# A change to a kernel

A Trainium2 kernel in Tile for eight cores. Each change is traced through the code before it is run; then its result is given, and at the end why.

## The reference

~~~python
import numpy as np
import jax
import jax.numpy as jnp
def _softmax(x, axis=-1):
    return jax.nn.softmax(x, axis=axis)
def _gelu(x):
    return jax.nn.gelu(x, approximate=True)
def _silu(x):
    return jax.nn.silu(x)
def _sigmoid(x):
    return jax.nn.sigmoid(x)
def _layernorm(x, axis=-1, eps=1e-05):
    m = jnp.mean(x, axis=axis, keepdims=True)
    v = jnp.var(x, axis=axis, keepdims=True)
    return (x - m) / jnp.sqrt(v + eps)
def _scatter_add(tgt, idx, src, axis=0):
    return tgt.at[idx].add(src)
def _segment_sum(src, seg, n):
    return jax.ops.segment_sum(src, seg, n)
kernel_name = 'mk_prb_d1_jaxref_r8_dca872'
def setup_float32(seed: int=0):
    np.random.seed(seed)
    _w = jnp.asarray
    def _L0_attn_setup():
        import jax, jax.numpy as jnp
        import numpy as np
        EMB = 128
        HEADS = 16
        HEAD_SIZE = EMB // HEADS
        B, T = (2, 256)
        key = jax.random.key(0)
        k1, k2, k3 = jax.random.split(key, 3)
        x = jax.random.normal(k1, (B, T, EMB), dtype=jnp.float32)
        w_qkv = jax.random.normal(k2, (EMB, 3 * EMB), dtype=jnp.float32) * EMB ** (-0.5)
        w_proj = jax.random.normal(k3, (EMB, EMB), dtype=jnp.float32) * EMB ** (-0.5)
        b_proj = jnp.zeros((EMB,), dtype=jnp.float32)
        return {'x': x, 'w_qkv': w_qkv, 'w_proj': w_proj, 'b_proj': b_proj}
    _L0_attn_in = _L0_attn_setup()
    def _L0_ffn_setup():
        import jax, jax.numpy as jnp
        import numpy as np
        HIDDEN = 128
        INTER = 512
        N_EXPERTS = 8
        TOP_K = 2
        INIT_STD = 0.02
        key = jax.random.key(0)
        ks = jax.random.split(key, 6)
        x = jax.random.normal(ks[0], (2, 128, HIDDEN), dtype=jnp.float32)
        Wg = jax.random.normal(ks[1], (N_EXPERTS, HIDDEN), dtype=jnp.float32) * INIT_STD
        W1 = jax.random.normal(ks[2], (N_EXPERTS, HIDDEN, INTER), dtype=jnp.float32) * INIT_STD
        b1 = jnp.zeros((N_EXPERTS, INTER), dtype=jnp.float32)
        W2 = jax.random.normal(ks[3], (N_EXPERTS, INTER, HIDDEN), dtype=jnp.float32) * INIT_STD
        b2 = jnp.zeros((N_EXPERTS, HIDDEN), dtype=jnp.float32)
        return {'x': x, 'Wg': Wg, 'W1': W1, 'b1': b1, 'W2': W2, 'b2': b2}
    _L0_ffn_in = _L0_ffn_setup()
    _d = {'L0_attn_x': _L0_attn_in['x'], 'L0_attn_w_qkv': _L0_attn_in['w_qkv'], 'L0_attn_w_proj': _L0_attn_in['w_proj'], 'L0_attn_b_proj': _L0_attn_in['b_proj'], 'L0_ffn_Wg': _L0_ffn_in['Wg'], 'L0_ffn_W1': _L0_ffn_in['W1'], 'L0_ffn_b1': _L0_ffn_in['b1'], 'L0_ffn_W2': _L0_ffn_in['W2'], 'L0_ffn_b2': _L0_ffn_in['b2']}
    _x0 = _d['L0_attn_x']
    _d['L0_attn_x'] = jax.random.normal(jax.random.fold_in(jax.random.key(0), 1), (4, 1024, 128), dtype=_x0.dtype)
    del _x0
    return _d
def reference_float32(L0_attn_x, L0_attn_w_qkv, L0_attn_w_proj, L0_attn_b_proj, L0_ffn_Wg, L0_ffn_W1, L0_ffn_b1, L0_ffn_W2, L0_ffn_b2):
    def _L0_attn_ref(x, w_qkv, w_proj, b_proj):
        import jax, jax.numpy as jnp
        import numpy as np
        EMB = 128
        HEADS = 16
        HEAD_SIZE = EMB // HEADS
        B, T = (2, 256)
        Bb, Tt, C = x.shape
        qkv = x @ w_qkv
        q, k, v = jnp.split(qkv, 3, axis=-1)
        q = q.reshape(Bb, Tt, HEADS, HEAD_SIZE).transpose(0, 2, 1, 3)
        k = k.reshape(Bb, Tt, HEADS, HEAD_SIZE).transpose(0, 2, 1, 3)
        v = v.reshape(Bb, Tt, HEADS, HEAD_SIZE).transpose(0, 2, 1, 3)
        scale = HEAD_SIZE ** (-0.5)
        wei = jnp.einsum('bhqd,bhkd->bhqk', q, k) * scale
        causal = jnp.tril(jnp.ones((Tt, Tt), dtype=bool))
        wei = jnp.where(causal, wei, -jnp.inf)
        wei = jax.nn.softmax(wei, axis=-1)
        out = jnp.einsum('bhqk,bhkd->bhqd', wei, v)
        out = out.transpose(0, 2, 1, 3).reshape(Bb, Tt, C)
        out = out @ w_proj + b_proj
        return out
    def _L0_ffn_ref(x, Wg, W1, b1, W2, b2):
        import jax, jax.numpy as jnp
        import numpy as np
        HIDDEN = 128
        INTER = 512
        N_EXPERTS = 8
        TOP_K = 2
        INIT_STD = 0.02
        orig_shape = x.shape
        xt = x.reshape(-1, HIDDEN)
        T = xt.shape[0]
        logits = xt @ Wg.T
        topk_logits, topk_idx = jax.lax.top_k(logits, TOP_K)
        w = jax.nn.softmax(topk_logits, axis=-1)
        rows = jnp.arange(T)[:, None]
        gates = jnp.zeros((T, N_EXPERTS), xt.dtype).at[rows, topk_idx].add(w)
        h = jnp.einsum('th,ehi->tei', xt, W1) + b1
        h = jax.nn.gelu(h, approximate=False)
        o = jnp.einsum('tei,eih->teh', h, W2) + b2
        y = jnp.einsum('te,teh->th', gates, o)
        return y.reshape(orig_shape)
    x = L0_attn_x
    xn = _layernorm(x, axis=-1)
    x = x + _L0_attn_ref(xn, L0_attn_w_qkv, L0_attn_w_proj, L0_attn_b_proj) + _L0_ffn_ref(xn, L0_ffn_Wg, L0_ffn_W1, L0_ffn_b1, L0_ffn_W2, L0_ffn_b2)
    return x
_drawn_inputs = setup_float32
def setup_float32(seed=0):
    import zlib
    import numpy as np
    out = dict(_drawn_inputs(seed))
    spreads = {'L0_attn_b_proj': (0.0, 0.1), 'L0_ffn_b1': (0.0, 0.483), 'L0_ffn_b2': (0.0, 0.1)}
    factors = {}
    for name, (base, spread) in spreads.items():
        noise = np.random.default_rng([zlib.crc32(name.encode()), seed]).standard_normal(out[name].shape)
        drawn = base * np.exp(spread * noise) if base else spread * noise
        out[name] = jnp.asarray(drawn.astype(out[name].dtype))
    for name, factor in factors.items():
        out[name] = (out[name] * factor).astype(out[name].dtype)
    return out
def setup_inputs():
    return {k: jnp.asarray(v).astype(jnp.bfloat16) for k, v in setup_float32(0).items()}
def reference(**inputs):
    out = reference_float32(**{k: v.astype(jnp.float32) for k, v in inputs.items()})
    return jax.tree.map(lambda v: v.astype(jnp.bfloat16), out)
~~~

## The kernel

This version passes the check below.

~~~python
import contextlib
import concourse.bass as bass
import concourse.tile as tile
from concourse import mybir
from concourse.masks import make_identity
BF = mybir.dt.bfloat16
F32 = mybir.dt.float32
I32 = mybir.dt.int32
ACTF = mybir.ActivationFunctionType
ALU = mybir.AluOpType
ET = mybir.EngineType
AX = mybir.AxisListType
PSUM = bass.MemoryType.PSUM
SCALE = 8 ** -0.5
BOUND = 70.0
CAP = 192
def input_shard_spec():
    return {"L0_attn_x": (("core_a", "core_b"), None, None)}
def kernel(tc, ins, outs):
    nc = tc.nc
    x = ins["L0_attn_x"]
    wqkv, wproj, bproj = ins["L0_attn_w_qkv"], ins["L0_attn_w_proj"], ins["L0_attn_b_proj"]
    Wg, W1, b1, W2, b2 = (ins["L0_ffn_" + k] for k in ("Wg", "W1", "b1", "W2", "b2"))
    out = outs[0]
    with contextlib.ExitStack() as st:
        cst = st.enter_context(tc.tile_pool(name="cst", bufs=1))
        pp = st.enter_context(tc.tile_pool(name="pp", bufs=4))
        sm = st.enter_context(tc.tile_pool(name="sm", bufs=2))
        psS = st.enter_context(tc.tile_pool(name="psS", bufs=2, space=PSUM))
        psA = st.enter_context(tc.tile_pool(name="psA", bufs=1, space=PSUM))
        def misc(shape, dt, name):
            return psA.tile(shape, dt, name=name, tag="misc")
        xin = cst.tile([128, 8, 128], BF, name="xin")
        xv = x[0].rearrange("(g j p) c -> g p j c", g=2, j=4)
        nc.sync.dma_start(out=xin[:, 0:2, :], in_=xv[0, :, 0:2, :])
        nc.scalar.dma_start(out=xin[:, 2:4, :], in_=xv[0, :, 2:4, :])
        wq = cst.tile([128, 384], BF, name="wq")
        nc.sync.dma_start(out=wq[:], in_=wqkv[:, :])
        nc.scalar.dma_start(out=xin[:, 4:8, :], in_=xv[1])
        wg = cst.tile([8, 128], BF, name="wg")
        nc.sync.dma_start(out=wg[:], in_=Wg[:, :])
        wp = cst.tile([128, 128], BF, name="wp")
        wpv = wproj.rearrange("(i jh r) c -> jh i r c", i=4, jh=2)
        for jh in range(2):
            nc.sync.dma_start(out=wp[64 * jh:64 * jh + 64, :], in_=wpv[jh])
        b2p = cst.tile([9, 128], BF, name="b2p")
        nc.sync.dma_start(out=b2p[0:8, :], in_=b2[:, :])
        nc.sync.dma_start(out=b2p[8:9, :], in_=bproj[:].unsqueeze(0))
        par_sp = nc.sync.partition_id() % 2
        xo = cst.tile([128, 4, 128], BF, name="xo")
        xov = x[0].rearrange("(c p two) d -> two p c d", p=128, two=2)
        nc.sync.dma_start(out=xo[:], in_=xov[bass.ds(par_sp, 1), :, :, :].squeeze(0))
        b1s = cst.tile([128, 512], BF, name="b1s")
        nc.gpsimd.memset(b1s[:].bitcast(F32), 0.0)
        nc.sync.dma_start(out=b1s[0:8, :], in_=b1[:, :])
        w1 = cst.tile([128, 8, 512], BF, name="w1")
        w2 = cst.tile([128, 8, 4, 128], BF, name="w2")
        for g in range(2):
            nc.sync.dma_start(out=w1[:, 4 * g:4 * g + 4, :], in_=W1[4 * g:4 * g + 4].rearrange("e h i -> h e i"))
            nc.sync.dma_start(out=w2[:, 4 * g:4 * g + 4], in_=W2[4 * g:4 * g + 4].rearrange("e (k p) h -> p e k h", p=128))
        regs = {}
        warm = cst.tile([128, 512], BF, name="warm")
        epst = cst.tile([128, 1], F32, name="epst")
        dmy = cst.tile([128, 1], F32, name="dmy")
        iot = cst.tile([128, 258], F32, name="iot")
        nc.gpsimd.iota(iot[:], pattern=[[1, 258]], base=0, channel_multiplier=-1, allow_small_or_imprecise_dtypes=True)
        ident = cst.tile([128, 128], BF, name="ident")
        msk = cst.tile([128, 64], BF, name="msk")
        ut = cst.tile([128, 128], BF, name="ut")
        def first():
            nc.vector.memset(warm[:], 0.0)
            regs["t"] = nc.tensor.partition_id() % 2
            wps = psA.tile([128, 512], F32, name="wps", tag="acc")
            for k in range(9):
                nc.tensor.matmul(wps[:], lhsT=warm[:, 0:128], rhs=warm[:], start=True, stop=True)
            nc.vector.memset(epst[:], 1e-5)
            nc.vector.memset(dmy[:], 0.0)
            regs["v"] = nc.vector.partition_id() % 2
            nc.vector.tensor_scalar(out=ident[:], in0=iot[:, 0:128], scalar1=0.0, scalar2=None, op0=ALU.is_equal)
            nc.vector.tensor_scalar(out=msk[:], in0=iot[:, 0:130].rearrange("p (q two) -> p two q", two=2)[:, bass.ds(regs["v"], 1), 0:64].squeeze(1),
                                    scalar1=0.0, scalar2=None, op0=ALU.is_ge)
        cm = cst.tile([128, 4, 4, 4, 8], BF, name="cm")
        nc.gpsimd.memset(cm[:].bitcast(F32), 0.0)
        for j in range(4):
            nc.gpsimd.memset(cm[:, j, :, j, :], 1.0)
        vz = cst.tile([128, 8, 8, 4, 16], BF, name="vz")
        def vz_fill(g):
            nc.gpsimd.memset(vz[:, 4 * g:4 * g + 4].bitcast(F32), 0.0)
            for kb in range(4 * g, 4 * g + 4):
                nc.gpsimd.memset(vz[:, kb, :, 1:3, 8:16], 1.0)
        wv = cst.tile([128, 8, 2, 8], BF, name="wv")
        for jl in range(2):
            nc.gpsimd.tensor_copy(out=wv[:, :, 1 - jl, :], in_=wq[:, 256:384].rearrange("c (a jl d) -> c a jl d", jl=2, d=8)[:, :, jl, :])
        vz_fill(0)
        ioe = cst.tile([128, 8], F32, name="ioe")
        nc.gpsimd.iota(ioe[:], pattern=[[1, 8]], base=0, channel_multiplier=0, allow_small_or_imprecise_dtypes=True)
        iop = cst.tile([128, 1], F32, name="iop")
        nc.gpsimd.iota(iop[:], pattern=[[1, 1]], base=0, channel_multiplier=1, allow_small_or_imprecise_dtypes=True)
        blk = cst.tile([128, 16], BF, name="blk")
        nc.gpsimd.memset(blk[:], 1.0)
        nc.gpsimd.affine_select(out=blk[:], in_=blk[:], pattern=[[-8, 16]], compare_op=ALU.is_ge, fill=0.0, base=0, channel_multiplier=1)
        nc.gpsimd.affine_select(out=blk[:], in_=blk[:], pattern=[[8, 16]], compare_op=ALU.is_ge, fill=0.0, base=7, channel_multiplier=-1)
        vz_fill(1)
        ios = cst.tile([128, CAP, 8], BF, name="ios")
        nc.gpsimd.iota(ios[:], pattern=[[1, CAP], [0, 8]], base=0, channel_multiplier=0, allow_small_or_imprecise_dtypes=True)
        ones = cst.tile([128, 128], BF, name="ones")
        nc.gpsimd.memset(ones[:], 1.0)
        iop2 = cst.tile([128, 1], F32, name="iop2")
        nc.gpsimd.iota(iop2[0:64, :], pattern=[[1, 1]], base=128, channel_multiplier=1, allow_small_or_imprecise_dtypes=True)
        nc.gpsimd.iota(iop2[64:128, :], pattern=[[1, 1]], base=128, channel_multiplier=1, allow_small_or_imprecise_dtypes=True)
        ohe = cst.tile([128, 8, CAP], BF, name="ohe")
        nc.gpsimd.memset(ohe[:], 1.0)
        nc.gpsimd.affine_select(out=ohe[:], in_=ohe[:], pattern=[[1, 8], [0, CAP]], compare_op=ALU.is_equal, fill=0.0, base=0, channel_multiplier=-1)
        wz = cst.tile([128, 4, 128], BF, name="wz")
        def make_wz():
            nc.vector.tensor_tensor(out=wz[:], in0=cm[:].rearrange("p j a b d -> p j (a b d)"),
                                    in1=wq[:, 0:128].unsqueeze(1).broadcast_to([128, 4, 128]), op=ALU.mult)
        stt = cst.tile([128, 8, 6], F32, name="stt")
        mv = cst.tile([128, 8, 2], F32, name="mv")
        rs = cst.tile([128, 8], F32, name="rs")
        nb = cst.tile([128, 8], F32, name="nb")
        xn = cst.tile([128, 8, 128], BF, name="xn")
        xnT = cst.tile([128, 2, 512], BF, name="xnT")
        kT = cst.tile([128, 1024], BF, name="kT")
        qz = cst.tile([128, 4, 512], BF, name="qz")
        MAGIC = float(0x5f3759df - 0x400000)
        def ln_stats(*js):
            for j in js:
                nc.vector.bn_stats(out=stt[:, j, :], in_=xin[:, j, :])
            for j in js:
                nc.vector.bn_aggr(out=mv[:, j, :], in_=stt[:, j, :])
        def ln_norm_first():
            sd = sm.tile([128, 4], F32, name="sd")
            nc.scalar.activation(out=sd[:], in_=mv[:, 0:4, 1], func=ACTF.Sqrt, bias=epst[:, 0:1])
            ln_stats(4)
            nc.vector.reciprocal(out=rs[:, 0:4], in_=sd[:])
            nc.vector.scalar_tensor_tensor(out=nb[:, 0:4], in0=mv[:, 0:4, 0], scalar=-1.0, in1=rs[:, 0:4], op0=ALU.mult, op1=ALU.mult)
            for j in (0, 2, 3):
                nc.vector.tensor_scalar(out=xn[:, j, :], in0=xin[:, j, :], scalar1=mv[:, j, 0:1], scalar2=rs[:, j:j + 1],
                                        op0=ALU.subtract, op1=ALU.mult)
            nc.scalar.activation(out=xn[:, 1, :], in_=xin[:, 1, :], func=ACTF.Identity, scale=rs[:, 1:2], bias=nb[:, 1:2])
            nc.scalar.activation(out=dmy[:], in_=dmy[:], func=ACTF.Exp)
        w4 = cst.tile([128, 4], F32, name="w4")
        si = cst.tile([128, 4], I32, name="si")
        y0 = cst.tile([128, 4], F32, name="y0")
        ya = cst.tile([128, 4], F32, name="ya")
        t4 = cst.tile([128, 4], F32, name="t4")
        def ln_seed():
            nc.vector.tensor_scalar(out=w4[:], in0=mv[:, 4:8, 1], scalar1=1e-5, scalar2=0.5, op0=ALU.add, op1=ALU.mult)
            nc.vector.tensor_scalar(out=si[:], in0=w4[:].bitcast(I32), scalar1=1, scalar2=None, op0=ALU.logical_shift_right)
            nc.vector.tensor_scalar(out=y0[:].bitcast(I32), in0=si[:], scalar1=-1.0, scalar2=MAGIC, op0=ALU.mult, op1=ALU.add)
        def ln_newton(it):
            y, o = (y0[:], ya[:]) if it == 0 else (ya[:], rs[:, 4:8])
            nc.vector.tensor_tensor(out=t4[:], in0=y, in1=y, op=ALU.mult)
            nc.vector.tensor_tensor(out=t4[:], in0=t4[:], in1=w4[:], op=ALU.mult)
            nc.vector.scalar_tensor_tensor(out=o, in0=t4[:], scalar=1.5, in1=y, op0=ALU.subtract, op1=ALU.mult)
        def ln_norm():
            for j in range(4, 8):
                nc.vector.tensor_scalar(out=xn[:, j, :], in0=xin[:, j, :], scalar1=mv[:, j, 0:1], scalar2=rs[:, j:j + 1],
                                        op0=ALU.subtract, op1=ALU.mult)
        def xn_transpose(g):
            tp = misc([128, 512], BF, "tp")
            for j in range(4):
                nc.tensor.transpose(tp[:, 128 * j:128 * j + 128], xn[:, 4 * g + j, :], ident[:])
            return tp
        def xn_evac(g, tp):
            nc.vector.tensor_copy(out=xnT[:, g], in_=tp[:])
        def all_cols(g):
            return xnT[:, g]
        def own_cols(g, par):
            return xnT[:, g].rearrange("c (n two) -> c two n", two=2)[:, bass.ds(par, 1)].squeeze(1)
        def qk(g):
            o = 512 * g
            pk = psS.tile([128, 3, 512], F32, name="pk", tag="S")
            nc.tensor.matmul(pk[:, 0, :], lhsT=wq[:, 128:256], rhs=all_cols(g), start=True, stop=True)
            for j in range(4):
                nc.tensor.matmul(pk[:, 1 + j // 2, 256 * (j % 2):256 * (j % 2) + 256], lhsT=wz[:, j, :], rhs=own_cols(g, regs["t"]), start=True, stop=True)
            return pk
        def qk_evac(g, pk):
            o = 512 * g
            nc.vector.tensor_copy(out=kT[:, o:o + 512], in_=pk[:, 0, :])
            for u in range(2):
                nc.scalar.copy(out=qz[:, 2 * u:2 * u + 2, 256 * g:256 * g + 256], in_=pk[:, 1 + u, :].rearrange("p (j n) -> p j n", j=2))
        def qk_late(g):
            o = 512 * g
            pk = misc([128, 512], F32, "pkl")
            nc.tensor.matmul(pk[:], lhsT=wq[:, 128:256], rhs=all_cols(g), start=True, stop=True)
            nc.vector.tensor_copy(out=kT[:, o:o + 512], in_=pk[:])
            for u in range(2):
                pk = misc([128, 2, 256], F32, "pkq")
                for j in range(2):
                    nc.tensor.matmul(pk[:, j, :], lhsT=wz[:, 2 * u + j, :], rhs=own_cols(g, regs["t"]), start=True, stop=True)
                nc.vector.tensor_copy(out=qz[:, 2 * u:2 * u + 2, 256 * g:256 * g + 256], in_=pk[:])
        def vv(g):
            o = 512 * g
            pv = misc([128, 4, 128], F32, "pv")
            for k in range(4):
                nc.tensor.matmul(pv[:, k, :], lhsT=all_cols(g)[:, 128 * k:128 * k + 128], rhs=wv[:].rearrange("c a s d -> c (a s d)"), start=True, stop=True)
            nc.vector.tensor_copy(out=vz[:, 4 * g:4 * g + 4, :, 1:3, 0:8].rearrange("p k a s d -> p (k a) s d"),
                                  in_=pv[:].rearrange("p k (a s d) -> p (k a) s d", s=2, d=8))
        xq = cst.tile([128, 512], BF, name="xq")
        gt = cst.tile([128, 4, 9], F32, name="gt")
        gT = cst.tile([9, 512], BF, name="gT")
        pm = cst.tile([128, 4, 8], BF, name="pm")
        sel = cst.tile([128, 4, 8], BF, name="sel")
        gb = cst.tile([128, 4, 9], BF, name="gb")
        cnt = cst.tile([1, 1], F32, name="cnt")
        D = [cst.tile([128, CAP, 8], BF, name="D%d" % c) for c in range(4)]
        xno = cst.tile([128, 4, 128], BF, name="xno")
        xg = cst.tile([128, 8, CAP], BF, name="xg")
        gbx = cst.tile([128, 8, 512], BF, name="gbx")
        grx = cst.tile([128, 4, 512], BF, name="grx")
        pT = cst.tile([8, 512], BF, name="pT")
        pb = cst.tile([128, 8, 512], BF, name="pb")
        pr = cst.tile([128, 4, 512], BF, name="pr")
        GT = cst.tile([128, 12, 512], BF, name="GT")
        osb = cst.tile([128, 12, 128], BF, name="osb")
        pdr = [nc.dram_tensor("slot_rows%d" % k, [8, 512], BF) for k in range(2)]
        unsafe = cst.tile([1, 1], I32, name="unsafe")
        def gating():
            for g in range(2):
                nc.vector.tensor_copy(out=xq[:, 256 * g:256 * g + 256], in_=own_cols(g, regs["v"]))
            wgT = cst.tile([128, 8], BF, name="wgT")
            tg = misc([128, 8], BF, "tg")
            nc.tensor.transpose(tg[:], wg[:], ident[0:8, 0:8])
            nc.vector.tensor_copy(out=wgT[:], in_=tg[:])
            pg = misc([128, 4, 8], F32, "pg")
            for c in range(4):
                nc.tensor.matmul(pg[:, c, :], lhsT=xq[:, 128 * c:128 * (c + 1)], rhs=wgT[:], start=True, stop=True)
            lg = cst.tile([128, 4, 8], F32, name="lg")
            nc.vector.tensor_copy(out=lg[:], in_=pg[:])
            mx = cst.tile([128, 4, 8], F32, name="mx")
            mi = cst.tile([128, 4, 8], mybir.dt.uint32, name="mi")
            for c in range(4):
                nc.vector.max(out=mx[:, c, :], in_=lg[:, c, :])
                nc.vector.max_index(out=mi[:, c, :], in_max=mx[:, c, :], in_values=lg[:, c, :])
            mif = cst.tile([128, 4, 2], F32, name="mif")
            nc.vector.tensor_copy(out=mif[:], in_=mi[:, :, 0:2])
            dl = cst.tile([128, 4], F32, name="dl")
            nc.vector.tensor_tensor(out=dl[:], in0=mx[:, :, 1], in1=mx[:, :, 0], op=ALU.subtract)
            ed = cst.tile([128, 4], F32, name="ed")
            nc.scalar.activation(out=ed[:], in_=dl[:], func=ACTF.Exp)
            wt = cst.tile([128, 4, 2], F32, name="wt")
            e1 = cst.tile([128, 4], F32, name="e1")
            nc.vector.tensor_scalar(out=e1[:], in0=ed[:], scalar1=1.0, scalar2=None, op0=ALU.add)
            nc.vector.reciprocal(out=wt[:, :, 0], in_=e1[:])
            nc.vector.tensor_tensor(out=wt[:, :, 1], in0=wt[:, :, 0], in1=ed[:], op=ALU.mult)
            nc.gpsimd.memset(gt[:], 1.0)
            oh = cst.tile([128, 2, 4, 8], F32, name="oh")
            og = cst.tile([128, 2, 4, 8], F32, name="og")
            for k in range(2):
                nc.vector.tensor_tensor(out=oh[:, k], in0=ioe[:].unsqueeze(1).broadcast_to([128, 4, 8]),
                                        in1=mif[:, :, k].unsqueeze(2).broadcast_to([128, 4, 8]), op=ALU.is_equal)
                nc.vector.tensor_tensor(out=og[:, k], in0=oh[:, k], in1=wt[:, :, k].unsqueeze(2).broadcast_to([128, 4, 8]), op=ALU.mult)
            nc.vector.tensor_tensor(out=gt[:, :, 0:8], in0=og[:, 0], in1=og[:, 1], op=ALU.add)
            nc.vector.tensor_copy(out=gb[:], in_=gt[:])
            tgt = misc([9, 512], BF, "tgt")
            for c in range(4):
                nc.tensor.transpose(tgt[:, 128 * c:128 * (c + 1)], gb[:, c, :], ident[:])
            nc.vector.tensor_copy(out=gT[:], in_=tgt[:])
            nc.vector.tensor_scalar(out=ut[:], in0=iot[:, 0:128], scalar1=0.0, scalar2=None, op0=ALU.is_ge)
            nc.vector.tensor_tensor(out=sel[:], in0=oh[:, 0], in1=oh[:, 1], op=ALU.add)
            pc = misc([128, 5, 8], F32, "pc")
            nc.tensor.matmul(pc[:, 0:4, :], lhsT=ut[:], rhs=sel[:], start=True, stop=False, skip_group_check=True)
            for c in range(4):
                nc.tensor.matmul(pc[:, c + 1:5, :], lhsT=ones[:], rhs=sel[:, c, :].unsqueeze(1).broadcast_to([128, 4 - c, 8]),
                                 start=False, stop=(c == 3), skip_group_check=True)
            pmf = cst.tile([128, 4, 8], F32, name="pmf")
            nc.vector.tensor_tensor(out=pmf[:], in0=pc[:, 0:4, :], in1=sel[:], op=ALU.mult)
            nc.vector.tensor_reduce(out=cnt[:], in_=pc[0:1, 4, :], axis=AX.X, op=ALU.max)
            nc.vector.tensor_scalar(out=pm[:], in0=pmf[:], scalar1=-1.0, scalar2=250.0, op0=ALU.add, op1=ALU.min)
        def dispatch():
            tpm = misc([8, 512], BF, "tpm")
            for c in range(4):
                nc.tensor.transpose(tpm[:, 128 * c:128 * (c + 1)], pm[:, c, :], ident[:])
            nc.vector.tensor_copy(out=pT[:], in_=tpm[:])
            for dr, src, full, half in ((pdr[0], pT[:], pb, pr), (pdr[1], gT[0:8, :], gbx, grx)):
                nc.sync.dma_start(out=dr[:, :], in_=src)
                nc.sync.dma_start(out=full[:], in_=dr[:, :].unsqueeze(0).broadcast_to([128, 8, 512]))
                prv = dr[:, :].rearrange("(u v) n -> v u n", v=2)
                for v in range(2):
                    nc.sync.dma_start(out=half[64 * v:64 * v + 64], in_=prv[v].unsqueeze(0).broadcast_to([64, 4, 512]))
            txo = misc([128, 4, 128], BF, "txo")
            for c in range(4):
                nc.tensor.transpose(txo[:, c, :], xq[:, 128 * c:128 * c + 128], ident[:])
            nc.vector.tensor_copy(out=xno[:], in_=txo[:])
            for c in range(4):
                nc.vector.tensor_tensor(out=D[c][:], in0=ios[:], in1=pm[:, c, :].unsqueeze(1).broadcast_to([128, CAP, 8]), op=ALU.is_equal)
        def dispatch_mm():
            for b in range(3):
                px = misc([128, 64, 8], F32, "px")
                for c in range(4):
                    nc.tensor.matmul(px[:], lhsT=xno[:, c, :], rhs=D[c][:, 64 * b:64 * b + 64, :], start=(c == 0), stop=(c == 3))
                nc.vector.tensor_copy(out=xg[:, :, 64 * b:64 * b + 64].rearrange("p e s -> p s e"), in_=px[:])
        def make_GT():
            nc.vector.tensor_scalar(out=GT[:, 0:8, :], in0=pb[:], scalar1=iop[:, 0:1], scalar2=None, op0=ALU.is_equal)
            nc.vector.tensor_scalar(out=GT[:, 8:12, :], in0=pr[:], scalar1=iop2[:, 0:1], scalar2=None, op0=ALU.is_equal)
        def gate_GT():
            nc.vector.tensor_tensor(out=GT[:, 0:8, :], in0=GT[:, 0:8, :], in1=gbx[:], op=ALU.mult)
            nc.vector.tensor_tensor(out=GT[:, 8:12, :], in0=GT[:, 8:12, :], in1=grx[:], op=ALU.mult)
        gel = [cst.tile([128, 4, CAP], BF, name="gel%d" % e) for e in range(8)]
        def up(e):
            ph = psS.tile([128, 3, 512], F32, name="ph", tag="S")
            for k in range(4):
                o = ph[:, k // 2, CAP * (k % 2):CAP * (k % 2) + CAP]
                nc.tensor.matmul(o, lhsT=b1s[:, 128 * k:128 * k + 128], rhs=ohe[:, e, :], start=True, stop=False)
                nc.tensor.matmul(o, lhsT=w1[:, e, 128 * k:128 * k + 128], rhs=xg[:, e, :], start=False, stop=True)
            return ph
        def gelu(e, ph):
            nc.scalar.activation(out=gel[e][:].rearrange("p (a b) s -> p a (b s)", b=2), in_=ph[:, 0:2, 0:2 * CAP], func=ACTF.Gelu)
        def down(q):
            po = misc([128, 4, 128], F32, "po")
            for a in range(4):
                t = 4 * q + a
                if t < 8:
                    for k in range(4):
                        nc.tensor.matmul(po[:, a, :], lhsT=gel[t][:, k, 0:128], rhs=w2[:, t, k, :], start=(k == 0), stop=(k == 3))
                else:
                    for v in range(2):
                        e = 2 * (t - 8) + v
                        for k in range(4):
                            nc.tensor.matmul(po[64 * v:64 * v + 64, a, :], lhsT=gel[e][:, k, 128:CAP], rhs=w2[:, e, k, :], start=(k == 0), stop=(k == 3),
                                             tile_position=(0, 64 * v))
            nc.vector.tensor_copy(out=osb[:, 4 * q:4 * q + 4, :], in_=po[:])
        def guard():
            am = cst.tile([128, 6], F32, name="am")
            qa = cst.tile([128, 512], BF, name="qa")
            kk = cst.tile([128, 1024], BF, name="kk")
            for g in range(2):
                nc.gpsimd.tensor_tensor(out=kk[:, 512 * g:512 * g + 512], in0=kT[:, 512 * g:512 * g + 512], in1=kT[:, 512 * g:512 * g + 512], op=ALU.mult)
            nc.gpsimd.tensor_tensor(out=qa[:], in0=qz[:, 0, :], in1=qz[:, 1, :], op=ALU.add)
            nc.gpsimd.tensor_tensor(out=qa[:], in0=qa[:], in1=qz[:, 2, :], op=ALU.add)
            nc.gpsimd.tensor_tensor(out=qa[:], in0=qa[:], in1=qz[:, 3, :], op=ALU.add)
            nc.gpsimd.tensor_tensor(out=qa[:], in0=qa[:], in1=qa[:], op=ALU.mult)
            for t, w in ((kk, 512), (qa, 256)):
                while w >= 64:
                    nc.vector.tensor_tensor(out=t[:, 0:w], in0=t[:, 0:w], in1=t[:, w:2 * w], op=ALU.max)
                    w //= 2
            nc.vector.tensor_reduce(out=am[:, 4:5], in_=kk[:, 0:64], axis=AX.X, op=ALU.max)
            nc.vector.tensor_reduce(out=am[:, 5:6], in_=qa[:, 0:64], axis=AX.X, op=ALU.max)
            qk1 = cst.tile([128, 1], BF, name="qk1")
            nc.vector.tensor_tensor(out=qk1[:], in0=am[:, 4:5], in1=am[:, 5:6], op=ALU.mult)
            ph = misc([1, 16], F32, "phb")
            nc.tensor.matmul(ph[:], lhsT=qk1[:], rhs=blk[:], start=True, stop=True)
            bm = cst.tile([1, 1], F32, name="bm")
            nc.vector.tensor_reduce(out=bm[:], in_=ph[:], axis=AX.X, op=ALU.max)
            ok = cst.tile([1, 2], F32, name="ok")
            nc.vector.tensor_scalar(out=ok[:, 0:1], in0=bm[:], scalar1=(BOUND / SCALE) ** 2 / 8 if BOUND > 0 else -1.0, scalar2=None, op0=ALU.is_le)
            nc.vector.tensor_scalar(out=ok[:, 1:2], in0=cnt[:], scalar1=CAP + 0.5, scalar2=None, op0=ALU.is_le)
            nc.vector.tensor_tensor(out=ok[:, 0:1], in0=ok[:, 0:1], in1=ok[:, 1:2], op=ALU.mult)
            nc.vector.tensor_scalar(out=unsafe[:], in0=ok[:, 0:1], scalar1=0.0, scalar2=None, op0=ALU.is_equal)
        SEG = [(0, 256), (256, 128), (384, 128)]
        def banks_of(sg):
            f = [([(i, j, k, 128 * k, 128) for k in range(4)], 512, None) for j in range(4) for i in range(4)]
            if sg == 0:
                return ([([(i, j, 3, 0, 64), (i, j, 1, 64, 192), (i, j, 0, 256, 256)], 512, "X") for j in range(4) for i in range(4)]
                        + [([(i, j, 2, 128 * j, 128) for j in range(4)], 512, "Y") for i in range(4)])
            if sg == 1:
                return f + [([(i, 2 * u + v, kb, 192 * v + col, w) for v in range(2) for (kb, col, w) in ((5, 0, 64), (4, 64, 128))], 384, "G")
                            for u in range(2) for i in range(4)]
            return f + [([(i, j, 7, 0, 64), (i, j, 6, 64, 128), (i, j, 4, 192, 128), (i, j, 5, 320, 128)], 448, "H") for j in range(4) for i in range(4)]
        def sets_of(sg):
            b = banks_of(sg)
            return [b[a:a + 3] for a in range(0, len(b), 3)]
        def do_S(sg, s):
            ps = psS.tile([128, 3, 512], F32, name="ps", tag="S")
            q1 = sum(SEG[sg])
            for k in range(max(len(l[0]) for l in s)):
                for b, l in enumerate(s):
                    if k < len(l[0]):
                        i, j, kb, col, n = l[0][k]
                        nc.tensor.matmul(ps[:, b, col:col + n], lhsT=kT[32 * i:32 * i + 32, 128 * kb:128 * kb + 128],
                                         rhs=qz[32 * i:32 * i + 32, j, q1 - n:q1], start=True, stop=True)
            return ps
        def runs(s):
            b = 0
            while b < len(s):
                e = b
                while e < len(s) and s[e][1:] == s[b][1:]:
                    e += 1
                yield b, e, s[b][1], s[b][2]
                b = e
        def do_exp(sg, s, ps):
            pt = pp.tile([128, 3, 512], BF, name="pt", tag="pt")
            widths = [l[1] for l in s]
            if len(set(widths)) == 1:
                nc.scalar.activation(out=pt[:, 0:len(s), 0:widths[0]], in_=ps[:, 0:len(s), 0:widths[0]], func=ACTF.Exp, scale=SCALE)
            else:
                for b, e, w, kind in runs(s):
                    nc.scalar.activation(out=pt[:, b:e, 0:w], in_=ps[:, b:e, 0:w], func=ACTF.Exp, scale=SCALE)
            for b, e, w, kind in runs(s):
                m = e - b
                if kind in ("X", "H"):
                    v = pt[:, b:e, 0:128].rearrange("p b (r q) -> p b r q", r=2)
                    nc.vector.tensor_tensor(out=v, in0=v, in1=msk[:].unsqueeze(1).unsqueeze(1).broadcast_to([128, m, 2, 64]), op=ALU.mult)
                if kind == "X":
                    v = pt[:, b:e, 256:320]
                    nc.vector.tensor_tensor(out=v, in0=v, in1=msk[:].unsqueeze(1).broadcast_to([128, m, 64]), op=ALU.mult)
                if kind == "G":
                    for r in range(2):
                        v = pt[:, b:e, 192 * r:192 * r + 128].rearrange("p b (r q) -> p b r q", r=2)
                        nc.vector.tensor_tensor(out=v, in0=v, in1=msk[:].unsqueeze(1).unsqueeze(1).broadcast_to([128, m, 2, 64]), op=ALU.mult)
                if kind == "Y":
                    v = pt[:, b:e, :].rearrange("p b (r q) -> p (b r) q", r=4)[:, :, 0:64]
                    nc.vector.tensor_tensor(out=v, in0=v, in1=msk[:].unsqueeze(1).broadcast_to([128, 4 * m, 64]), op=ALU.mult)
            return pt
        started = set()
        def do_PV(sg, s, pt, acc):
            nq = SEG[sg][1]
            for k in range(max(len(l[0]) for l in s)):
                for b, l in enumerate(s):
                    if k < len(l[0]):
                        i, j, kb, col, n = l[0][k]
                        jh, sl = j // 2, 1 - j % 2
                        first = (sg, i) not in started
                        started.add((sg, i))
                        nc.tensor.matmul(acc[32 * i:32 * i + 32, nq * jh + nq - n:nq * jh + nq],
                                         lhsT=vz[:, kb, 2 * i + jh, 2 * sl:2 * sl + 2, :].rearrange("p s w -> p (s w)"),
                                         rhs=pt[:, b, col:col + n], start=first, stop=False, skip_group_check=True, tile_position=(0, 32 * i))
        oT = [cst.tile([128, 128], BF, name="oT%d" % c) for c in range(4)]
        def attn_out(sg, acc):
            nq = SEG[sg][1]
            ncq = nq // 128
            aS = sm.tile([128, 2, 2, 128], BF, name="aS")
            av = acc[:, 0:2 * nq].rearrange("p (jh cq q) -> p jh cq q", jh=2, q=128)
            if sg == 2:
                nc.vector.tensor_copy(out=aS[:, 0, 0:ncq], in_=av[:, 0])
                nc.scalar.copy(out=aS[:, 1, 0:ncq], in_=av[:, 1])
            else:
                nc.vector.tensor_copy(out=aS[:, :, 0:ncq], in_=av)
            tq = misc([128, 32, 16], BF, "tq") if sg < 2 else psS.tile([128, 32, 16], BF, name="tq2", tag="S")
            for cq in range(ncq):
                for jh in range(2):
                    a = 2 * cq + jh
                    nc.tensor.transpose(tq[:, 8 * a:8 * a + 8, :].rearrange("q a w -> q (a w)"), aS[:, jh, cq, :], ident[:])
            n = 16 * ncq
            rec = sm.tile([128, 32], F32, name="rec")
            nc.vector.reciprocal(out=rec[:, 0:n], in_=tq[:, 0:n, 8])
            on = sm.tile([128, 32, 8], BF, name="on")
            nc.vector.tensor_tensor(out=on[:, 0:n], in0=tq[:, 0:n, 0:8], in1=rec[:, 0:n].unsqueeze(2).broadcast_to([128, n, 8]), op=ALU.mult)
            to = misc([128, 2, 128], BF, "to") if sg < 2 else psS.tile([128, 2, 128], BF, name="to2", tag="S")
            for cq in range(ncq):
                nc.tensor.transpose(to[:, cq, :], on[:, 16 * cq:16 * cq + 16, :].rearrange("q a d -> q (a d)"), ident[:])
            for cq in range(ncq):
                nc.vector.tensor_copy(out=oT[SEG[sg][0] // 128 + cq][:], in_=to[:, cq, :])
        yb = cst.tile([128, 4, 128], BF, name="yb")
        def combine_pre(c):
            py = misc([128, 128], F32, "py")
            nc.tensor.matmul(py[:], lhsT=ident[:], rhs=xo[:, c, :], start=True, stop=False)
            nc.tensor.matmul(py[:], lhsT=gT[:, 128 * c:128 * c + 128], rhs=b2p[:], start=False, stop=False)
            for t in range(12):
                nc.tensor.matmul(py[:], lhsT=GT[:, t, 128 * c:128 * c + 128], rhs=osb[:, t, :], start=False, stop=False)
            return py
        def combine_post(c, py):
            nc.tensor.matmul(py[:], lhsT=oT[c][:], rhs=wp[:], start=False, stop=True)
            nc.vector.tensor_copy(out=yb[:, c, :], in_=py[:])
        def slow():
            nmask = cst.tile([128, 1024], F32, name="nmask")
            kq = cst.tile([128, 1024], F32, name="kq")
            ysl = cst.tile([128, 4, 128], F32, name="ysl")
            sS = cst.tile([128, 1024], F32, name="sS")
            pS = cst.tile([128, 1024], BF, name="pS")
            pTs = cst.tile([128, 8, 128], BF, name="pTs")
            s4 = cst.tile([128, 4], F32, name="s4")
            qa = cst.tile([128, 512], BF, name="qas")
            qc = cst.tile([128, 128], BF, name="qc")
            qh = cst.tile([128, 128], BF, name="qh")
            osl = cst.tile([128, 128], BF, name="osl")
            oTs = cst.tile([128, 128], BF, name="oTs")
            vs = cst.tile([128, 8, 16, 8], BF, name="vs")
            bs = cst.tile([128, 16], F32, name="bs")
            gsx = cst.tile([128, 4, 512], BF, name="gsx")
            b1f = cst.tile([128, 8, 4], F32, name="b1f")
            tb = misc([128, 4, 8], BF, "tb")
            for k in range(4):
                nc.tensor.transpose(tb[:, k, :], b1s[0:8, 128 * k:128 * k + 128], ident[0:8, 0:8])
            nc.vector.tensor_copy(out=b1f[:], in_=tb[:].rearrange("p k e -> p e k"))
            for jh in range(2):
                nc.vector.tensor_copy(out=bs[:, 8 * jh:8 * jh + 8].rearrange("p (i jl) -> p i jl", jl=2),
                                      in_=blk[:].rearrange("p (i jh jl) -> p jh i jl", i=4, jh=2)[:, jh])
                for i in range(4):
                    for jl in range(2):
                        nc.vector.tensor_copy(out=vs[:, :, 8 * jh + 2 * i + jl, :], in_=vz[:, :, 2 * i + jh, 2 - jl, 0:8])
            nc.vector.tensor_tensor(out=qa[:], in0=qz[:, 0, :], in1=qz[:, 1, :], op=ALU.add)
            nc.vector.tensor_tensor(out=qa[:], in0=qa[:], in1=qz[:, 2, :], op=ALU.add)
            nc.vector.tensor_tensor(out=qa[:], in0=qa[:], in1=qz[:, 3, :], op=ALU.add)
            for a in range(4):
                nc.vector.tensor_scalar(out=kq[:, 256 * a:256 * a + 256], in0=iot[:, bass.ds(1 - regs["v"], 256)], scalar1=iop[:, 0:1], scalar2=256.0 * a - 1.0,
                                        op0=ALU.subtract, op1=ALU.add)
            nc.vector.memset(ysl[:], 0.0)
            gsl = cst.tile([128, 4, 8], F32, name="gsl")
            b1e = cst.tile([128, 4], F32, name="b1e")
            nc.vector.tensor_copy(out=gsl[:], in_=gt[:, :, 0:8])
            with tc.For_i(0, 8, 1) as e:
                nc.vector.tensor_copy(out=b1e[:], in_=b1f[:, bass.ds(e, 1), :].squeeze(1))
                w1e = w1[:, bass.ds(e, 1), :].squeeze(1)
                for hf in range(2):
                    ph = psS.tile([128, 3, 512], F32, name="phs", tag="S")
                    for q in range(2):
                        nc.tensor.matmul(ph[:, q, :], lhsT=w1e[:, 256 * hf + 128 * q:256 * hf + 128 * q + 128], rhs=xq[:], start=True, stop=True)
                        nc.scalar.activation(out=gsx[:, 2 * hf + q, :], in_=ph[:, q, :], func=ACTF.Gelu, bias=b1e[:, 2 * hf + q:2 * hf + q + 1])
                for c in range(4):
                    po = misc([128, 128], F32, "pos")
                    for ic in range(4):
                        nc.tensor.matmul(po[:], lhsT=gsx[:, ic, 128 * c:128 * c + 128], rhs=w2[:, bass.ds(e, 1), ic, :].squeeze(1), start=(ic == 0), stop=(ic == 3))
                    nc.vector.scalar_tensor_tensor(out=ysl[:, c, :], in0=po[:], scalar=gsl[:, c, bass.ds(e, 1)], in1=ysl[:, c, :], op0=ALU.mult, op1=ALU.add)
            with tc.For_i(0, 4, 1) as c:
                nc.vector.tensor_scalar(out=nmask[:], in0=kq[:], scalar1=0.0, scalar2=-1e30, op0=ALU.is_gt, op1=ALU.mult)
                nc.vector.tensor_scalar(out=kq[:], in0=kq[:], scalar1=-256.0, scalar2=None, op0=ALU.add)
                nc.vector.tensor_copy(out=qc[:], in_=qa[:, bass.ds(128 * c, 128)])
                with tc.For_i(0, 16, 1) as s:
                    nc.vector.tensor_scalar(out=qh[:], in0=qc[:], scalar1=bs[:, bass.ds(s, 1)], scalar2=None, op0=ALU.mult)
                    ps = psS.tile([128, 3, 512], F32, name="pss", tag="S")
                    for b in range(2):
                        nc.tensor.matmul(ps[:, b, :], lhsT=qh[:], rhs=kT[:, 512 * b:512 * b + 512], start=True, stop=True)
                    nc.vector.tensor_tensor(out=sS[:], in0=ps[:, 0:2, :].rearrange("p b w -> p (b w)"), in1=nmask[:], op=ALU.add)
                    nc.vector.tensor_reduce(out=s4[:, 0:1], in_=sS[:], axis=AX.X, op=ALU.max)
                    nc.vector.tensor_scalar(out=s4[:, 1:2], in0=s4[:, 0:1], scalar1=-SCALE, scalar2=None, op0=ALU.mult)
                    nc.scalar.activation(out=pS[:], in_=sS[:], func=ACTF.Exp, scale=SCALE, bias=s4[:, 1:2])
                    nc.vector.tensor_reduce(out=s4[:, 2:3], in_=pS[:], axis=AX.X, op=ALU.add)
                    nc.vector.reciprocal(out=s4[:, 3:4], in_=s4[:, 2:3])
                    tps = misc([128, 8, 128], BF, "tps")
                    for kb in range(8):
                        nc.tensor.transpose(tps[:, kb, :], pS[:, 128 * kb:128 * kb + 128], ident[:])
                    nc.vector.tensor_copy(out=pTs[:], in_=tps[:])
                    po = misc([128, 8], F32, "pos")
                    for kb in range(8):
                        nc.tensor.matmul(po[:], lhsT=pTs[:, kb, :], rhs=vs[:, kb, bass.ds(s, 1), :].squeeze(1), start=(kb == 0), stop=(kb == 7))
                    nc.vector.tensor_scalar(out=osl[:, bass.ds(8 * s, 8)], in0=po[:], scalar1=s4[:, 3:4], scalar2=None, op0=ALU.mult)
                tpo = misc([128, 128], BF, "tpo")
                nc.tensor.transpose(tpo[:], osl[:], ident[:])
                nc.vector.tensor_copy(out=oTs[:], in_=tpo[:])
                py = misc([128, 128], F32, "pys")
                nc.tensor.matmul(py[:], lhsT=ident[:], rhs=xo[:, bass.ds(c, 1), :].squeeze(1), start=True, stop=False)
                nc.tensor.matmul(py[:], lhsT=gT[:, bass.ds(128 * c, 128)], rhs=b2p[:], start=False, stop=False)
                nc.tensor.matmul(py[:], lhsT=oTs[:], rhs=wp[:], start=False, stop=True)
                yc = ysl[:, bass.ds(c, 1), :].squeeze(1)
                nc.vector.tensor_tensor(out=yc, in0=yc, in1=py[:], op=ALU.add)
            nc.vector.tensor_copy(out=xo[:], in_=ysl[:])
            nc.vector.memset(gbx[:], 0.0)
            nc.vector.memset(grx[:], 0.0)
            nc.vector.memset(gT[:], 0.0)
            nc.vector.memset(wp[:], 0.0)
            nc.vector.memset(qz[:], 0.0)
            for c in range(3):
                nc.vector.memset(oT[c][:], 0.0)
        class Attn:
            def __init__(self):
                self.todo = [(sg, s) for sg in range(3) for s in sets_of(sg)]
                self.first = [next(n for n, t in enumerate(self.todo) if t[0] == sg) for sg in range(3)]
                self.n = 0
                self.ps = None
                self.acc = None
            def run(self, upto, prefetch=True):
                while self.n < upto:
                    n, (sg, s) = self.n, self.todo[self.n]
                    ps = self.ps if self.ps is not None else do_S(sg, s)
                    self.ps = None
                    if n in self.first:
                        self.acc = psA.tile([128, 512], F32, name="acc", tag="acc")
                    pt = do_exp(sg, s, ps)
                    if n + 1 < len(self.todo) and (n + 1 < upto or prefetch):
                        self.ps = do_S(*self.todo[n + 1])
                    do_PV(sg, s, pt, self.acc)
                    if n + 1 in self.first:
                        attn_out(sg, self.acc)
                    self.n += 1
        def send(cc, every, sem, c):
            return cc.remote_dma_broadcast_einops(every[:].rearrange("p b t f -> p (b t) f"), yb[:, c, :], remote_sem=sem, repeat="R p f -> S p R f")
        def recv_store(cc, every, sem, inc, c):
            cc.wait_inc(sem, inc, acquire=[every[:]])
            nc.sync.dma_start(out=out[:, 256 * c:256 * c + 256, :].rearrange("b (p t) d -> p b (t d)", t=2),
                              in_=every[:].rearrange("p b t f -> p b (t f)"))
        at = Attn()
        total = len(at.todo)
        with tc.manual_schedule(engines={ET.DVE, ET.PE, ET.Activation}):
            first()
            ln_stats(0, 1, 2, 3)
            ln_norm_first()
            make_wz()
            tp = xn_transpose(0)
            ln_stats(5)
            xn_evac(0, tp)
            pk = qk(0)
            ln_stats(6)
            qk_evac(0, pk)
            vv(0)
            at.ps = do_S(0, at.todo[0][1])
            ln_stats(7)
            ln_seed()
        at.run(1)
        ln_newton(0)
        ln_newton(1)
        ln_norm()
        tp = xn_transpose(1)
        xn_evac(1, tp)
        at.run(2)
        qk_late(1)
        at.run(3)
        vv(1)
        gating()
        dispatch()
        at.run(5)
        guard()
        at.run(at.first[1])
        dispatch_mm()
        make_GT()
        at.run(at.first[2], prefetch=False)
        flag = nc.values_load(unsafe[0:1, 0:1], min_val=0, max_val=1)
        with tc.If(flag != 0, preferred_fallthrough_block=False):
            slow()
        for e in range(8):
            gelu(e, up(e))
        every = [cst.tile([128, 4, 2, 128], BF, name="every%d" % c) for c in range(4)]
        with tc.collective(replica_groups=[list(range(8))], shared_outs=[e[:] for e in every], sems=4) as cc:
            sems = cc.sems
            gate_GT()
            at.run(at.first[2] + 2)
            for q in range(3):
                down(q)
                at.run(at.n + 1)
            for c in range(4):
                if c == 3:
                    at.run(total - 1)
                py = combine_pre(c)
                if c == 3:
                    at.run(total)
                    attn_out(2, at.acc)
                combine_post(c, py)
                inc = send(cc, every[c], sems[c], c)
                recv_store(cc, every[c], sems[c], inc, c)
                if c < 3:
                    at.run(at.n + 1)
~~~

## The check

Each version is built for the chip and then run in the instruction-level simulator with its race detector on. The run must end, and the outputs must be finite and agree with the reference within bounds. A version can fail by a data race, a semaphore race, a deadlock, NaN or inf, wrong values, a read of memory that it has not written, or a refusal by the build. The simulator fills memory that was never written with NaN and refuses most reads of bytes that still belong to an earlier tile. Tile gives a tile its slot at its first write; tiles of one tag take their slots in the order in which the code first writes them, while other ready work may be reordered; a deadlock over slots is found when the kernel is built.

## Change 1, to the kernel above

~~~diff
--- before.py
+++ after.py
@@ -65,7 +65,7 @@
         iot = cst.tile([128, 258], F32, name="iot")
         nc.gpsimd.iota(iot[:], pattern=[[1, 258]], base=0, channel_multiplier=-1, allow_small_or_imprecise_dtypes=True)
         ident = cst.tile([128, 128], BF, name="ident")
-        msk = cst.tile([128, 64], BF, name="msk")
+        msk = cst.tile([128, 2, 64], BF, name="msk")
         ut = cst.tile([128, 128], BF, name="ut")
         def first():
             nc.vector.memset(warm[:], 0.0)
@@ -77,8 +77,9 @@
             nc.vector.memset(dmy[:], 0.0)
             regs["v"] = nc.vector.partition_id() % 2
             nc.vector.tensor_scalar(out=ident[:], in0=iot[:, 0:128], scalar1=0.0, scalar2=None, op0=ALU.is_equal)
-            nc.vector.tensor_scalar(out=msk[:], in0=iot[:, 0:130].rearrange("p (q two) -> p two q", two=2)[:, bass.ds(regs["v"], 1), 0:64].squeeze(1),
-                                    scalar1=0.0, scalar2=None, op0=ALU.is_ge)
+            for r in range(2):
+                nc.vector.tensor_scalar(out=msk[:, r, :], in0=iot[:, 0:130].rearrange("p (q two) -> p two q", two=2)[:, bass.ds(regs["v"], 1), 0:64].squeeze(1),
+                                        scalar1=0.0, scalar2=-30000.0, op0=ALU.is_lt, op1=ALU.mult)
         cm = cst.tile([128, 4, 4, 4, 8], BF, name="cm")
         nc.gpsimd.memset(cm[:].bitcast(F32), 0.0)
         for j in range(4):
@@ -362,15 +363,21 @@
         def sets_of(sg):
             b = banks_of(sg)
             return [b[a:a + 3] for a in range(0, len(b), 3)]
-        def do_S(sg, s):
+        MASKED = {"X": ((0, 2), (256, 1)), "Y": ((0, 1), (128, 1), (256, 1), (384, 1)), "G": ((0, 2), (192, 2)), "H": ((0, 2),), None: ()}
+        def do_S(sg, s, fill=0):
             ps = psS.tile([128, 3, 512], F32, name="ps", tag="S")
             q1 = sum(SEG[sg])
+            for k in range(fill):
+                nc.tensor.matmul(ps[:, 0, :], lhsT=warm[:, 0:128], rhs=warm[:], start=True, stop=True)
             for k in range(max(len(l[0]) for l in s)):
                 for b, l in enumerate(s):
                     if k < len(l[0]):
                         i, j, kb, col, n = l[0][k]
                         nc.tensor.matmul(ps[:, b, col:col + n], lhsT=kT[32 * i:32 * i + 32, 128 * kb:128 * kb + 128],
-                                         rhs=qz[32 * i:32 * i + 32, j, q1 - n:q1], start=True, stop=True)
+                                         rhs=qz[32 * i:32 * i + 32, j, q1 - n:q1], start=(k == 0), stop=True, skip_group_check=True)
+            for b, l in enumerate(s):
+                for col, r in MASKED[l[2]]:
+                    nc.tensor.matmul(ps[:, b, col:col + 64 * r], lhsT=ident[:], rhs=msk[:, 0:r, :], start=False, stop=True, skip_group_check=True)
             return ps
         def runs(s):
             b = 0
@@ -388,21 +395,6 @@
             else:
                 for b, e, w, kind in runs(s):
                     nc.scalar.activation(out=pt[:, b:e, 0:w], in_=ps[:, b:e, 0:w], func=ACTF.Exp, scale=SCALE)
-            for b, e, w, kind in runs(s):
-                m = e - b
-                if kind in ("X", "H"):
-                    v = pt[:, b:e, 0:128].rearrange("p b (r q) -> p b r q", r=2)
-                    nc.vector.tensor_tensor(out=v, in0=v, in1=msk[:].unsqueeze(1).unsqueeze(1).broadcast_to([128, m, 2, 64]), op=ALU.mult)
-                if kind == "X":
-                    v = pt[:, b:e, 256:320]
-                    nc.vector.tensor_tensor(out=v, in0=v, in1=msk[:].unsqueeze(1).broadcast_to([128, m, 64]), op=ALU.mult)
-                if kind == "G":
-                    for r in range(2):
-                        v = pt[:, b:e, 192 * r:192 * r + 128].rearrange("p b (r q) -> p b r q", r=2)
-                        nc.vector.tensor_tensor(out=v, in0=v, in1=msk[:].unsqueeze(1).unsqueeze(1).broadcast_to([128, m, 2, 64]), op=ALU.mult)
-                if kind == "Y":
-                    v = pt[:, b:e, :].rearrange("p b (r q) -> p (b r) q", r=4)[:, :, 0:64]
-                    nc.vector.tensor_tensor(out=v, in0=v, in1=msk[:].unsqueeze(1).broadcast_to([128, 4 * m, 64]), op=ALU.mult)
             return pt
         started = set()
         def do_PV(sg, s, pt, acc):
@@ -544,6 +536,8 @@
             nc.vector.memset(qz[:], 0.0)
             for c in range(3):
                 nc.vector.memset(oT[c][:], 0.0)
+        def fill_of(n, s):
+            return 2 if n < 3 else (1 if s[0][2] in (None, "H") else 0)
         class Attn:
             def __init__(self):
                 self.todo = [(sg, s) for sg in range(3) for s in sets_of(sg)]
@@ -554,13 +548,13 @@
             def run(self, upto, prefetch=True):
                 while self.n < upto:
                     n, (sg, s) = self.n, self.todo[self.n]
-                    ps = self.ps if self.ps is not None else do_S(sg, s)
+                    ps = self.ps if self.ps is not None else do_S(sg, s, fill_of(n, s))
                     self.ps = None
                     if n in self.first:
                         self.acc = psA.tile([128, 512], F32, name="acc", tag="acc")
                     pt = do_exp(sg, s, ps)
                     if n + 1 < len(self.todo) and (n + 1 < upto or prefetch):
-                        self.ps = do_S(*self.todo[n + 1])
+                        self.ps = do_S(*self.todo[n + 1], fill_of(n + 1, self.todo[n + 1][1]))
                     do_PV(sg, s, pt, self.acc)
                     if n + 1 in self.first:
                         attn_out(sg, self.acc)
~~~

### Trace

1. The diff, hunk by hunk.
 - `msk` becomes [128, 2, 64] bf16 in pool `cst`.
 - `first()` writes `msk[:, r, :]` twice, with `is_lt` times -30000.
 - `do_S` gains `fill`, a `MASKED` table, warm-up matmuls into `ps[:, 0, :]`, `start=(k == 0)`, `skip_group_check=True` and mask matmuls of `ident` by `msk`. These touch tag "S", three banks per slot.
 - `do_exp` loses the DVE multiplies on `pt`.
 - `fill_of` is added, and the two calls in `run` pass its value.

2. Mask values. The old mask kept an element where iot >= 0. The new one is `op0=ALU.is_lt, op1=ALU.mult` with -30000, so kept elements get zero (possibly -0) and the others get -30000. Near 30000 bf16 steps by 128, so the stored value is 234 * 128 = 29952, negated. `ident` as lhsT gives ident.T @ msk = msk, with one nonzero product per output. The exponent argument becomes about 0.3536 * (s - 29952), near -10590 for moderate s. Does exp there make NaN? The Trainium skill's page on ScalarE activation tables describes a low saturation cubic below the first binade and a high one beyond the threshold, and the ScalarE page gives exp(-Inf) = 0. A finite large negative argument therefore saturates towards 0, and the bf16 probability is zero. This matches the removed multiply.

3. Column cover, one kind at a time.
 - X bank: scores at 0:64, 64:256, 256:512. Masks (0,2) and (256,1) cover 0:128 and 256:320, the columns of the removed multiplies.
 - Y bank: four blocks of 128. Masks cover 0:64, 128:192, 256:320, 384:448, as the old r=4 view did.
 - G bank: scores at 0:64, 64:192, 192:256, 256:384. Masks (0,2) and (192,2) cover 0:128 and 192:320, equal to the old `192 * r:192 * r + 128`.
 - H bank: scores 0:64, 64:192, 192:320, 320:448. The mask covers 0:128.
 - A None bank has the empty tuple, so no KeyError arises.
 All masked columns have been written by score matmuls, and none is masked twice.

4. Written bits. Is a later score matmul with `start=False` added onto an older tile's data? Each bank's k = 0 matmul has `start=True`. Its output spans 128 partitions (lhsT has 128 columns), so all four quadrants of that 2 KiB bank are cleared. For X, k = 0 writes 0:64 and sets those bits; k = 1 writes 64:256 where bits are clear and overwrites; k = 2 does the same on 256:512. The mask at 0:128 then finds bits set and adds. The old form, with `start=True` on every piece, would have cleared the bits of 0:64 at k = 1, and the mask would have overwritten those scores. The changed flag prevents exactly that.

5. Mixed sets. Segment 0 has 16 X and 4 Y banks; set 5 is X15, Y0, Y1 and set 6 holds two Y banks. The k loop runs to the longest list, and each bank meets its own k = 0 before its k = 1. Segment 1 has 24 banks; set 5 is one full bank and two G. Segment 2 has 32 banks, so its last set has two H banks. The mask loop follows all score loops. In mixed-width sets `do_exp` still reads only `0:w`, so unused columns 384:512 or 448:512 stay unread.

6. Fill matmuls. `warm` is [128, 512], zeroed first in `first()` and never rewritten. The output `ps[:, 0, :]` is 512 fp32, exactly one bank. A fill sets all bits of bank 0; the k = 0 score matmul clears them again with `start=True`, so even zeros left behind are overwritten. Sets 1 and 2 receive 2 fills, later full and H sets 1, and set 0 none, because the direct call `do_S(0, at.todo[0][1])` uses the default.

7. Row tiles. Can a fill or mask matmul with K = 128 overlap a K = 32 score matmul in the same bank? The skill's PSUM page says that two row tiles of one tiling mode writing one bank x quadrant collide. Inside one bank the row index i is constant for all four kinds and for None: 32i is one tile, repeated. A fill or mask uses all four row groups, including group i. The TensorE page has concurrency for tiles in distinct row groups, and PSUM writes landing in issue order. A 128-row matmul shares the sub-arrays of tile i, so it is not a second independent row tile. In `combine_pre` the passing code also adds a K = 9 product between K = 128 products in one bank. Mask matmuls on banks 0, 1 and 2 share row group 0 onward among themselves and go to distinct banks. No collision follows from the printed lines.

8. Operand shapes. The mask rhs is [128, r, 64] bf16 and its output [128, 64r] fp32; the sizes are 64 or 128 on both sides. The rhs is contiguous, with both operands starting at partition 0. Does the builder demand equal ranks? The printed matmuls elsewhere either match ranks (`px` with `D[c]`) or rearrange, so nothing shows a refusal or an acceptance for a matmul. Element counts and the single-bank limit hold: the largest end is 448 of 512. This remains a small residue.

9. Group checks. Mask and score matmuls carry `skip_group_check=True`, and the stop flag has no effect on hardware by the PSUM page. The fill opens and closes its own group with start and stop true, so nothing is left open when the k = 0 matmul begins. The later ACT read follows `stop=True`.

10. Who writes `msk` and `ident` before the first read? In manual order `first()` places `ident` and both `msk` writes on DVE, before `do_S(0, ...)` is issued on PE. The cross-engine waits are Tile's. `regs["v"]` is defined before the r loop. `MASKED` is assigned before any call of `do_S`; `fill_of` precedes `at.run(1)`. No other reader of `msk` remains: `slow()` uses `nmask`.

11. Slots. A fill may be ready before the `kT` columns it precedes; does it take a slot that an earlier tile needs? Tag "S" has two slots, and its first writes follow code order. For set 1 the predecessors are `pk` and set 0's `ps`; the fill waits for `pk` to be released by `qk_evac`, which precedes it in code. The later score matmuls wait only on earlier evacuations. At `at.run(at.first[2], prefetch=False)` nothing is held into the If. So every slot wait points backward and no cycle closes. The sum stays 2 * 3 + 1 + 1 = 8 banks, unchanged.

12. Removed block. DVE no longer writes `pt`; ACT writes it and PE reads it in `do_PV`, so one producer remains and Tile tracks that edge. The written width is `0:w`, and `do_PV` reads pieces inside it: 448 for H, 384 for G. All `pt` values are finite.

13. After `slow()`, `qz` is zero, segment-2 scores are 0 or -29952, and the unmasked blocks give exp(0) = 1, so the denominators are positive. `wp` is zero, so the attention part vanishes as before.

14. Weighing. The riskiest new access is the accumulating mask matmul on columns written at different k; `start=(k == 0)` closes it, with the column table of step 3. What remains open is the rank difference of step 8, and to a lesser degree the row-tile mixing of step 7. No certain fault was found, so the forecast is that the version passes.

Verdict before the run: it passes the check (chance of passing: 85 in 100).

### Result

The version passed the check.

## Why change 1 passed

A near version gave wrong values:

~~~text
AssertionError: relative error 2.768863e-02 > 2e-2
assert 0.027688629255410505 < 0.02
~~~

From that version to this one:

~~~diff
--- before.py
+++ after.py
@@ -375,5 +375,5 @@
                         i, j, kb, col, n = l[0][k]
                         nc.tensor.matmul(ps[:, b, col:col + n], lhsT=kT[32 * i:32 * i + 32, 128 * kb:128 * kb + 128],
-                                         rhs=qz[32 * i:32 * i + 32, j, q1 - n:q1], start=True, stop=True, skip_group_check=True)
+                                         rhs=qz[32 * i:32 * i + 32, j, q1 - n:q1], start=(k == 0), stop=True, skip_group_check=True)
             for b, l in enumerate(s):
                 for col, r in MASKED[l[2]]:
~~~

The mask now enters PSUM by accumulation: `lhsT=ident[:], rhs=msk[:, 0:r, :], start=False` must add 0 or -29952 onto scores already in the bank. That depends on the written-bits. The rule is from the Trainium skill's PSUM page: a start matmul clears the bits of the whole 2 KiB bank in the quadrants it writes, and a matmul without it overwrites wherever the bit is clear.

`start=(k == 0)` keeps this right. The score matmuls clear each bank once, at k = 0, together with any bits that a fill has set in bank 0; later pieces land on clear bits in disjoint columns and overwrite, and the mask finds every bit of its columns set.

The near version had `start=True` on every piece. In an X bank the k = 2 piece (256:512) clears the bits of 0:256, so the mask on 0:128 replaces the scores; kept keys become exp(0) = 1 while masked ones still vanish. The mask on 256:320 still adds. Y loses three of its four masked blocks, G loses 0:128 and 192:256, H loses 0:128. All of this stays finite, which fits `relative error 2.768863e-02 > 2e-2`: wrong attention weights in part of the columns, not NaN.

The kernel before the change also had `start=True` on every piece, but nothing accumulated there: the mask was a DVE multiply on `pt`.

The trace in hindsight. The forecast was right. Step 4 decided it: it followed the bits of an X bank through k = 0, 1, 2 and foresaw the near version's fault. Steps 3 and 5 supplied the column cover and the mixed sets. 

The pass settles step 8 for the builder: a [128, r, 64] rhs against a two-dimensional output is accepted. Step 7 rested partly on inference about a 128-row matmul and a 32-row one sharing a bank. The checker raised no collision there, but the PSUM page's row-tile warning names different row tiles of one tiling mode and does not treat this mix; on a chip it is not run.

To carry over. When a matmul with `start=False` is added onto a bank filled by several matmuls, follow the written-bits of the whole bank through every `start=True`, not only those of the columns each one writes.
